# A change to a kernel

A Trainium2 kernel in raw Bass. Each change is traced through the code before it is run; then its result is given, and at the end why.

## The inputs

From the reference program:

~~~python
kernel_name = 'mk_adj_preln_d2_adj_r2_4ba3f4'
_drawn_inputs = setup_inputs
def setup_inputs(seed: int=0):
    np.random.seed(seed)
    _w = jnp.asarray
    def _rec_inputs():
        import jax
        import jax.numpy as jnp
        _gk = jax.random.key(seed)
        x = -0.0005207 + 1.001 * jax.random.normal(jax.random.fold_in(_gk, 1), (4096, 128), jnp.float32)
        _a = jax.random.bernoulli(jax.random.fold_in(_gk, 2), 0.000488281, (4096, 4096))
        adj = _a.astype(jnp.int32)
        return (x, adj)
    x, adj = _rec_inputs()
    def _L0_gnn_setup():
        import jax, jax.numpy as jnp
        import numpy as np
        N, IN_DIM, OUT_DIM = (4096, 128, 128)
        NEG_INF = -1000000000.0
        key = jax.random.key(seed)
        k1, k2, k3, k4 = jax.random.split(key, 4)
        X = jax.random.normal(k1, (N, IN_DIM), dtype=jnp.float32)
        A = jax.random.randint(k2, (N, N), 0, 2).astype(jnp.int32)
        W_fc = jax.random.normal(k3, (IN_DIM, OUT_DIM), dtype=jnp.float32) * (1.0 / np.sqrt(IN_DIM))
        b_fc = jnp.zeros((OUT_DIM,), dtype=jnp.float32)
        w_att = jax.random.normal(k4, (2 * OUT_DIM,), dtype=jnp.float32) * (1.0 / np.sqrt(2 * OUT_DIM))
        b_att = jnp.zeros((), dtype=jnp.float32)
        return {'X': X, 'A': A, 'W_fc': W_fc, 'b_fc': b_fc, 'w_att': w_att, 'b_att': b_att}
    _L0_gnn_all = _L0_gnn_setup()
    _L0_gnn_in = {k: v for k, v in _L0_gnn_all.items() if k in ('W_fc', 'b_fc', 'w_att', 'b_att')}
    del _L0_gnn_all
    def _L1_gnn_setup():
        import jax, jax.numpy as jnp
        import numpy as np
        NUM_HEADS = 4
        ALPHA = 0.2
        NEG_INF = -9000000000000000.0
        LN_EPS = 1e-05
        key = jax.random.key(seed)
        k_x, k_adj, k_W, k_a, k_g, k_b = jax.random.split(key, 6)
        N, Fin, Fout = (2048, 128, 128)
        head_dim = Fout // NUM_HEADS
        x = jax.random.normal(k_x, (N, Fin), dtype=jnp.float32)
        adj = jax.random.randint(k_adj, (N, N), 0, 2, dtype=jnp.int32)
        lim_W = 1.414 * np.sqrt(6.0 / (Fin + Fout))
        W = jax.random.uniform(k_W, (Fin, Fout), jnp.float32, -lim_W, lim_W)
        lim_a = 1.414 * np.sqrt(6.0 / (2 * head_dim + 1))
        a = jax.random.uniform(k_a, (2 * head_dim, 1), jnp.float32, -lim_a, lim_a)
        gamma = jax.random.normal(k_g, (Fout,), dtype=jnp.float32) * 0.1 + 1.0
        beta = jax.random.normal(k_b, (Fout,), dtype=jnp.float32) * 0.1
        return {'x': x, 'adj': adj, 'W': W, 'a': a, 'gamma': gamma, 'beta': beta}
    _L1_gnn_all = _L1_gnn_setup()
    _L1_gnn_in = {k: v for k, v in _L1_gnn_all.items() if k in ('W', 'a', 'gamma', 'beta')}
    del _L1_gnn_all
    return {'x': x, 'adj': adj, 'L0_gnn_W_fc': _L0_gnn_in['W_fc'], 'L0_gnn_b_fc': _L0_gnn_in['b_fc'], 'L0_gnn_w_att': _L0_gnn_in['w_att'], 'L0_gnn_b_att': _L0_gnn_in['b_att'], 'L1_gnn_W': _L1_gnn_in['W'], 'L1_gnn_a': _L1_gnn_in['a'], 'L1_gnn_gamma': _L1_gnn_in['gamma'], 'L1_gnn_beta': _L1_gnn_in['beta']}
def setup_inputs(seed=0):
    import zlib
    import numpy as np
    out = dict(_drawn_inputs(seed))
    spreads = {'L0_gnn_b_fc': (0.0, 0.1)}
    factors = {}
    for name, (base, spread) in spreads.items():
        noise = np.random.default_rng([zlib.crc32(name.encode()), seed]).standard_normal(out[name].shape)
        drawn = base * np.exp(spread * noise) if base else spread * noise
        out[name] = jnp.asarray(drawn.astype(out[name].dtype))
    for name, factor in factors.items():
        out[name] = (out[name] * factor).astype(out[name].dtype)
    return out
~~~

## The kernel

This version passes the check below. Parts that the changes do not touch are left out, as marked.

~~~python
import concourse.bass as bass
from concourse import mybir
from contextlib import ExitStack
def gnn_two_layers(nc, x, adj, w_fc, b_fc, w_att, b_att, w1, a1, gamma, beta, out):
    f32 = mybir.dt.float32
    bf16 = mybir.dt.bfloat16
    f16 = mybir.dt.float16
    f8 = mybir.dt.float8e4
    i32 = mybir.dt.int32
    u32 = mybir.dt.uint32
    u16 = mybir.dt.uint16
    i8 = mybir.dt.int8
# ... lines 13 to 16 left out
    N, D = x.shape
    P = 128
    NB = N // P
    NT = NB // 2
    HEADS = 4
    DH = D // HEADS
    C0 = D + 1
    W0 = 3 * C0 + 1
    C1 = DH + 1
# ... lines 26 to 34 left out
    BANK = 512
    x_v = x.rearrange("(t m p) d -> m t (p d)", m=P, p=2)
    out_v = out.rearrange("(t m p) d -> m t (p d)", m=P, p=2)
# ... lines 38 to 41 left out
    with ctx:
        def sb(name, shape, dt):
            return ctx.enter_context(nc.sbuf_tensor(name, shape, dt))
        def sem(name):
            return ctx.enter_context(nc.semaphore(name))
# ... lines 47 to 71 left out
        arena_b = sb("arena_b", [P, V0_BYTES + GB * DH * 4], u8)
# ... lines 73 to 77 left out
        a1_row = part(arena_b, 20224, [2 * DH], f32)
        ROW_ATT, ROW_FC, ROW_BETA, ROW_A1, ROW_B = 0, 2 * D, 3 * D, 4 * D, 4 * D + 2 * DH
        weight_rows = part(arena_a, 36864, [640], f32)[0:1, :]
        by_att = [part(arena_b, 20480 + n * 1024, [2, D], f32) for n in range(2)]
        by_a1 = part(arena_b, 22528, [2, HEADS, DH], f32)
# ... lines 83 to 88 left out
        v1 = part(arena_b, 0, [GROUPS, 3, C1], bf16)
        v1_bytes = GROUPS * W1 * 2
        res_bytes = GB * 2 * C1 * 4
        res = part(arena_b, v1_bytes, [GB, 2, C1], f32)
        xb = part(arena_b, V0_BYTES, [2, 2, D], f32)
        units = [arena_a[:, 16384 + n * 4096:16384 + (n + 1) * 4096] for n in range(6)]
        at_b = v1_bytes + res_bytes
        units += [arena_b[:, at_b + n * 4096:at_b + (n + 1) * 4096] for n in range(RING - 6)]
        unit_i8 = [v.bitcast(i8).rearrange("p (i b) -> p i b", b=2) for v in units]
        unit_u16 = [v.bitcast(u16) for v in units]
        unit_u32 = [v.bitcast(u32) for v in units]
        unit_f8 = [v.bitcast(f8).rearrange("p (i b) -> p i b", b=2) for v in units]
        arena_d = sb("arena_d", [P, 2 * E0 * 4], u8)
        wx0 = part(arena_d, 0, [E0], f32)
        bias0 = part(arena_d, E0 * 4, [E0], f32)
        ac = part(arena_d, 0, [HEADS, 2, NB], f32)
        spare = sb("spare", [P, 2 * P + E1 + D], f32)
        ident, ones = spare[:, 0:P], spare[:, P:2 * P]
        wx1, hsum0 = spare[:, 2 * P:2 * P + E1], spare[:, 2 * P + E1:2 * P + E1 + D]
        lone_rows = spare[:, 0:GB * DH].rearrange("p (n c) -> p n c", c=DH)
        ident_h = sb("ident_h", [P, P], f16)
# ... lines 110 to 115 stand in the diff
        hT = cent_hT[:, 2 * D:4 * D].rearrange("p (k d) -> p k d", k=2)
        prods = [v.rearrange("p (j b c) -> p j b c", b=2, c=C1) for v in (late[:, :], cent_hT[:, :])]
        stats = sb("stats", [P, 2, 6], f32)
        mv = sb("mv", [P, NB, 2], f32)
        std = sb("std", [P, NB], f32)
        rstd = sb("rstd", [P, NB], f32)
        bd = sb("bd", [P, HEADS, NB, 2], f32)
        nsj = sb("nsj", [P, HEADS, NB], f32)
        lone = sb("lone", [P, NB], f32)
        fac = sb("fac", [P, NB], f32)
        wj = sb("wj", [P, NB], f32)
        small = sb("small", [P, 16], f32)
        columns = sb("columns", [P, 8], f32)
        eps, neg_half, max_neg, batt = [columns[:, k:k + 1] for k in range(4)]
# ... lines 130 to 136 stand in the diff
        si_flat = [part(arena_d, 4 * D, [HEADS * GB], f32),
                   agg[:, :, :].rearrange("p k c -> p (k c)")[:, 0:HEADS * GB]]
        siT = [part(arena_d, 0, [P], f32)[0:HEADS * GB, :], hsum0[0:HEADS * GB, :]]
        ps = ctx.enter_context(nc.psum_tensor("ps", [P, 8 * BANK], f32))
        ps_words = [ps[:, k * BANK:(k + 1) * BANK].bitcast(f16) for k in range(2)]
        ps_codes = [ps[:, k * BANK:(k + 1) * BANK].bitcast(u16) for k in range(2)]
        ps_l0 = [[ps[:, (2 + 2 * u + k) * BANK:(2 + 2 * u + k) * BANK + W0] for k in range(2)]
                 for u in range(2)]
        ps_l0_pair = [ps[:, (2 + 2 * u) * BANK:(4 + 2 * u) * BANK].rearrange("p (k c) -> p k c", k=2)
                      for u in range(2)]
        ps_t = ps[:, 6 * BANK:6 * BANK + 2 * D].rearrange("p (k c) -> p k c", k=2)
        ps_p = ps[:, 7 * BANK:7 * BANK + 2 * E1].rearrange("p (k c) -> p k c", k=2)
        ps_t2 = [ps_t, ps[:, 4 * BANK:4 * BANK + 2 * D].rearrange("p (k c) -> p k c", k=2)]
        ps_p2 = [ps_p, ps[:, 5 * BANK:5 * BANK + 2 * E1].rearrange("p (k c) -> p k c", k=2)]
        hT2 = [hT[:, :, :], cent[:, :, :]]
        ps_si = [ps[0:HEADS * GB, at:at + P] for at in (6 * BANK + 2 * D, 2 * BANK)]
        ps_rows = [ps[:, 2 * BANK:2 * BANK + 4 * D], ps[:, 3 * BANK:3 * BANK + 2 * DH + 1]]
        ps_colsum = ps[:, 6 * BANK + P:6 * BANK + P + D]
        ps_acc = ps[:, :].rearrange("p (b c) -> p b c", c=BANK)
        waits_passed = sem("waits_passed")
        X_LOADS = 4
# ... lines 158 to 199 left out
        x1_made = sem("x1_made")
# ... lines 201 to 212 left out
        bexp_in = sem("bexp_in")
# ... lines 214 to 216 left out
        exps_made = sem("exps_made")
# ... lines 218 to 227 left out
        q_used = sem("q_used")
        rest_used = sem("rest_used")
        bank_done = sem("bank_done")
        bank_read = sem("bank_read")
# ... lines 232 to 254 left out
        o_norm = sem("o_norm")
        o_gam = sem("o_gam")
        o_gam_dve = sem("o_gam_dve")
        o_made = sem("o_made")
        o_made_dve = sem("o_made_dve")
        o_out = sem("o_out")
        NU = NT
        BANKS = 8
# ... lines 263 to 270 left out
        OG = 4
        NOG = NB // OG
        FIRST_GROUPS, POOL_GROUPS, VECTOR_GROUPS, SHARED_GROUPS = (0, 1, 2), (3,), (4,), (5, 6, 7)
# ... lines 274 to 285 left out
        def mean_variance(dve, raw, done, first, count, steps):
# ... lines 287 to 290 left out
            nc.vector.tensor_tensor(total, even, odd, ALU.add).then_inc(done, 1)
            nc.vector.tensor_tensor(var, raw[:, :, 2], raw[:, :, 5], ALU.add).then_inc(done, 1)
            dve.wait_ge(done, steps + 3)
            nc.vector.tensor_scalar(mean, total, 0.5, None, ALU.mult).then_inc(done, 1)
            nc.vector.tensor_tensor(gap2, gap, gap, ALU.mult).then_inc(done, 1)
            nc.vector.tensor_scalar(var, var, 1.0 / D, None, ALU.mult).then_inc(done, 1)
            dve.wait_ge(done, steps + 6)
            nc.vector.scalar_tensor_tensor(out=var, in0=gap2, scalar=0.25, in1=var,
                                           op0=ALU.mult, op1=ALU.add).then_inc(done, 1)
# ... lines 300 to 321 left out
        def v1_quarter(q, js=slice(0, QB)):
# ... lines 323 to 325 left out
        def v1_product(eng, waiter, h, q):
            prod4, _, _ = v1_quarter(q)
            js = slice(q * QB, (q + 1) * QB)
# ... lines 329 to 331 left out
            bd_h = bd[:, h, js, :]
            eng.tensor_copy(prod4[:, :, :, DH], bd_h)
            rows = hx[:, js, h * DH:(h + 1) * DH]
            eng.tensor_tensor(prod4[:, :, :, 0:DH], rows.unsqueeze(2).to_broadcast([P, QB, 2, DH]),
                              bd_h.unsqueeze(3).to_broadcast([P, QB, 2, DH]), ALU.mult)\
# ... lines 337 to 345 left out
        def v1_high(act, h, q):
            _, prod, dst = v1_quarter(q)
            act.wait_ge(v1_prod, h * NQ + q + 1)
            if h > 0:
                act.wait_ge(rest_used, (h - 1) * (2 * NU) + NU + (q + 1) * (QB // 2) + 2)
# ... lines 351 to 355 left out
        def o_rows(n):
            return hx[:, n * OG:(n + 1) * OG, 0:D]
        def o_x1_rows(n):
            return o_x1_half[n // (NOG // 2)][:, n % (NOG // 2) * OG:(n % (NOG // 2) + 1) * OG, :]
        block = ctx.enter_context(nc.Block())
        @block.sync
        def _(sp):
            for n in range(X_LOADS):
                ts = slice(n * NT // X_LOADS, (n + 1) * NT // X_LOADS)
                sp.dma_start(xin.rearrange("p (t q) d -> p t (q d)", q=2)[:, ts], x_v[:, ts]).then_inc(x_in[n], 16)
            def masks_read(t, q):
                if q == 0:
                    sp.wait_ge(masked_act, t)
                else:
                    at = DVE_Q.index(q)
                    sp.wait_ge(masked, t * len(DVE_Q) + at + 1 - len(DVE_Q))
            def body(t):
                for q in range(4):
                    if not isinstance(t, int) or t > 0:
                        masks_read(t, q)
                    sp.dma_start(stage[q], adj_v[t, q // 2][:, (q % 2) * HALF:(q % 2 + 1) * HALF])\
                      .then_inc(adj_in[q], 16)
            sp.wait_ge(w_in, 16 * 6)
# ... lines 379 to 381 left out
            with sp.Fori(2, NT // 2) as half:
                body(half * 2)
                body(half * 2 + 1)
            si_v = si_dram.rearrange("(g h b) m -> h g (b m)", h=HEADS, g=2)
            def rows(h, g):
                sp.dma_start(srow[g], si_v[h, g].partition_broadcast(P)).then_inc(srow_in[g], 16)
            def first_rows(g):
                masks_read(NT, g)
                sp.wait_ge(siT_made, g + 1)
                n = HEADS * GB
                sp.dma_start(si_dram[g * n:(g + 1) * n], siT[g]).then_inc(si_out[g], 16)
                sp.wait_ge(si_out[g], 16)
# ... lines 394 to 396 left out
            def row_free(w):
                sp.wait_ge(cmp_act, (w + 1) * NU)
                sp.wait_ge(cmp_dve, w * DVE_CMPS + len(units_of(w)))
                sp.wait_ge(rest_used, w * NU + NU - 2 + 2)
            for w in range(2, 2 * HEADS):
                row_free(w - 2)
                rows(w // 2, w % 2)
            sp.wait_ge(v1_made, HEADS * NQ)
            sp.dma_start(gam, gamma.partition_broadcast(P)).then_inc(gb_in, 16)
            for u in range(2):
                sp.wait_ge(x1_stored[u], 16 * (NT // 2))
            for g in range(2):
                row_free(2 * HEADS - 2 + g)
                sp.dma_start(o_x1_half[g].rearrange("p (t q) d -> p t (q d)", q=2),
                             x1_dram[:, g * (GB // 2):(g + 1) * (GB // 2)]).then_inc(o_x1[g], 16)
            def store(n):
                sp.dma_start(out_v[:, n * (OG // 2):(n + 1) * (OG // 2)],
                             o_x1_rows(n).rearrange("m (t p) d -> m t (p d)", p=2)).then_inc(o_out, 16)
            for n in FIRST_GROUPS:
                sp.wait_ge(o_made_dve, n + 1)
                store(n)
# ... lines 418 to 427 stand in the diff
            nc.gpsimd.memset(ident_h[:, :], 0.0).then_inc(zeros, 1)
            nc.gpsimd.memset(ones[:, :], 1.0).then_inc(consts, 1)
            nc.gpsimd.memset(eps[:, :], EPS).then_inc(consts, 1)
            nc.gpsimd.memset(neg_half[:, :], -0.5).then_inc(consts, 1)
            pool.wait_ge(zeros, 2)
            for m in (ident, ident_h):
                nc.gpsimd.affine_select(out=m[:, :], in_=m[:, :], compare_op=ALU.not_equal, fill=1.0,
                                        base=0, pattern=[[-1, P]], channel_multiplier=1).then_inc(consts, 1)
            nc.gpsimd.memset(pair_sum[:, :, :], 0.0).then_inc(pair_steps, 1)
            def keep_rows(s):
                v = s % 2
                pool.wait_ge(cent_made, NT + s + 1)
                nc.gpsimd.tensor_tensor(xb[:, v], xb[:, v], bet[:, :].unsqueeze(1).to_broadcast([P, 2, D]), ALU.add)\
                    .then_inc(x1_beta, 1)
                pool.wait_ge(x1_beta, s + 1)
                pool.dma_start(x1_dram[:, s], flat(xb[:, v])).then_inc(x1_stored[v], 16)
                if s + 2 < NT:
                    pool.wait_ge(x1_stored[v], 16 * (s // 2 + 1))
                    pool.dma_start(flat(xb[:, v]), x_v[:, s + 2]).then_inc(xb_in[v], 16)
            pool.wait_ge(rows_made, 5)
            for s in range(2):
                pool.dma_start(flat(xb[:, s]), x_v[:, s]).then_inc(xb_in[s], 16)
            for t in range(NT):
                pool.wait_ge(h0_made, t + 1)
                pool.wait_ge(pair_steps, t + 1)
                nc.gpsimd.tensor_tensor(pair_sum[:, :, :], pair_sum[:, :, :], hx[:, 2 * t:2 * t + 2, 0:D], ALU.add)\
                    .then_inc(pair_steps, 1)
            pool.wait_ge(colsum_read, 1)
            nc.gpsimd.memset(colsum[:, :], 0.0).then_inc(colsum_steps, 1)
            pool.wait_ge(colsum_steps, 1)
# ... lines 458 to 463 stand in the diff
                    pool.wait_ge(colsum_steps, B + 2)
            def add_adjacency(h, g, n):
                u = (2 * h + g) * NU + n
                pool.wait_ge(q_used, u + 3)
                pool.dma_start(unit_u16[slot(u)], adj_word[:, n, g * HALF:(g + 1) * HALF],
                               accum_op=ALU.add).then_inc(rest_in[slot(u)], 16)
            def summing(h, g):
                pool.wait_ge(bank_read, (2 * h + g + 1) * BANKS + 1)
            def rows_for_lone(h, g):
                if h + g > 0:
                    pool.wait_ge(head_out, 2 * h + g)
                nc.gpsimd.tensor_tensor(lone_rows, lone[:, g * GB:(g + 1) * GB].unsqueeze(2).to_broadcast([P, GB, DH]),
                                        hsum1[:, h:h + 1, 0:DH].to_broadcast([P, GB, DH]), ALU.mult)\
                    .then_inc(lone_made, 1)
            for h in range(HEADS):
                for g in range(2):
                    for n in range(NU):
                        if n not in FLIPPED:
                            add_adjacency(h, g, n)
                    summing(h, g)
# ... lines 484 to 491 left out
            pool.wait_ge(bank_read, 2 * HEADS * BANKS + 1)
            for k, n in enumerate(POOL_GROUPS):
                pool.wait_ge(o_norm, n + 1)
                nc.gpsimd.tensor_tensor(o_rows(n), o_rows(n), gam[:, :].unsqueeze(1).to_broadcast([P, OG, D]),
                                        ALU.mult).then_inc(o_gam, 1)
                pool.wait_ge(o_gam, k + 1)
                nc.gpsimd.tensor_tensor(o_x1_rows(n), o_rows(n), o_x1_rows(n), ALU.add).then_inc(o_made, 1)
        @block.scalar
        def _(act):
            act.dma_start(wx0[:, 0:D], w_fc).then_inc(w_in, 16)
            for at, n, vector in ((ROW_ATT, 2 * D, w_att), (ROW_FC, D, b_fc), (ROW_BETA, D, beta),
                                  (ROW_A1, 2 * DH, a1.rearrange("n o -> (n o)")), (ROW_B, 1, b_att)):
# ... lines 504 to 521 left out
            for to, of in ((att_row, ps_rows[0][:, 0:2 * D]), (bias0[:, 0:D], ps_rows[0][:, 2 * D:3 * D]),
                           (bet, ps_rows[0][:, 3 * D:4 * D]), (a1_row, ps_rows[1][:, 0:2 * DH]),
                           (batt, ps_rows[1][:, 2 * DH:2 * DH + 1])):
# ... lines 525 to 534 left out
            for t in range(NT):
                if t < NT // 2:
                    for B in (NT + 2 * t, NT + 2 * t + 1):
                        last = nc.scalar.activation(xin[:, B, :], xin[:, B, :], ACT.Relu,
                                                    bias=neg_mean[:, B:B + 1])
# ... lines 540 to 550 left out
            def cast_high(c):
                js = slice(c * CH, (c + 1) * CH)
                act.wait_ge(v0_scaled, c + 1)
                nc.scalar.activation(v0_parts[:, js, 0, :], hx[:, js, 0:C0], ACT.Copy).then_inc(v0_high, 1)
            def cast_middle(c):
                js = slice(c * CH, (c + 1) * CH)
# ... lines 557 to 600 left out
            def deviation(g):
                blk = slice(g * GB, (g + 1) * GB)
# ... lines 603 to 608 left out
            def compare_unit(h, g, n):
                u = (2 * h + g) * NU + n
                if user_before(u) is not None:
                    act.wait_ge(rest_used, user_before(u) + 3)
# ... lines 613 to 620 left out
            for half in range(2, NT // 2 - 1):
                body(half * 2, 0, True, True)
                body(half * 2 + 1, 1, True, True)
# ... lines 624 to 633 left out
                act.wait_ge(rstd_made, s + 1)
                for k in range(2):
                    nc.scalar.activation(row(hx, 2 * s + k), ps_p[:, k, :], ACT.Copy,
                                         scale=rstd[:, 2 * (s % 2) + k:2 * (s % 2) + k + 1]).then_inc(h1_made, 1)
            deviation0(NT - 3)
            act.wait_ge(q_made, 2)
            act.wait_ge(srow_in[0], 16)
            act.wait_ge(masked, NT * len(DVE_Q))
            compare_unit(0, 0, 0)
            turned_rows(NT - 3)
            deviation0(NT - 2)
            compare_unit(0, 0, 1)
            compare_unit(0, 0, 2)
            projected_rows(NT - 3)
            turned_rows(NT - 2)
            projected_rows(NT - 2)
            compare_unit(0, 0, 3)
            deviation0(NT - 1)
            turned_rows(NT - 1)
            nc.scalar.activation(columns[:, 6:7], eps[:, :], ACT.Exp).then_inc(exp_table, 1)
            projected_rows(NT - 1)
# ... lines 655 to 661 stand in the diff
            compare_block(0, 0, 4, 1).then_inc(cmp_act, 1)
            act.wait_ge(si_out[0], 16)
            act.wait_ge(aexp_in, 2)
            for k, t_k in enumerate((t_b, t_c)):
                nc.scalar.activation(ac[:, :, k, :], t_k, ACT.Exp).then_inc(exps_made, 1)
            act.wait_ge(nsj_late, 1)
            for h in range(HEADS):
                for g in range(2):
                    if h + g > 0:
                        act.wait_ge(srow_in[g], h * 16 + 16)
                    for jj in range(PAIRS):
                        at = (2 * h + g) * PAIRS + jj
                        if at * 2 > EARLY:
                            compare_unit(h, g, 2 * jj)
                        if at in EARLY_MIDDLES:
                            v1_middle(act, *V1_MIDDLES[at])
                        if at * 2 + 1 > EARLY:
                            compare_unit(h, g, 2 * jj + 1)
                        if at in V1_MIDDLES and at not in EARLY_MIDDLES:
                            v1_middle(act, *V1_MIDDLES[at])
                        if at in V1_HIGHS:
                            v1_high(act, *V1_HIGHS[at])
            def normalise(g, groups):
# ... lines 685 to 690 stand in the diff
            deviation(0)
            normalise(0, FIRST_GROUPS + POOL_GROUPS)
            deviation(1)
            normalise(1, SHARED_GROUPS)
        @block.vector
        def _(dve):
            for b in range(NB):
                if b % (NB // X_LOADS) == 0:
                    dve.wait_ge(x_in[b // (NB // X_LOADS)], 16)
                nc.vector.bn_stats(raw0[:, b, :], xin[:, b, :]).then_inc(stats_made, 1)
            dve.wait_ge(stats_made, NB)
            mean_variance(dve, raw0, aggr_made, 0, NB, 0)
            dve.wait_ge(aggr_made, 7)
            nc.vector.tensor_scalar(neg_mean, mv[:, :, 0], -1.0, None, ALU.mult).then_inc(neg_mean_made, 1)
            def centre(t):
                for B in (2 * t, 2 * t + 1):
                    last = nc.vector.tensor_scalar(xin[:, B, :], xin[:, B, :], mv[:, B, 0:1], 0.0,
                                                   ALU.subtract, ALU.max)
                last.then_inc(cent_made, 2)
            centre(0)
            dve.wait_ge(w_in, 16 * 6)
            dve.wait_ge(rows_made, 5)
            att = att_row.rearrange("p (k d) -> p k d", k=2)
            nc.vector.tensor_tensor(by_att[0], wx0[:, 0:D].unsqueeze(1).to_broadcast([P, 2, D]), att, ALU.mult)\
# ... lines 715 to 717 left out
            nc.vector.tensor_reduce(wx0[:, D:E0], by_att[0], AX, ALU.add).then_inc(wx_made, 1)
            for t in range(2, NT // 2):
                centre(t)
            nc.vector.tensor_tensor(by_att[1], bias0[:, 0:D].unsqueeze(1).to_broadcast([P, 2, D]), att, ALU.mult)\
                .then_inc(wx_products, 1)
            dve.wait_ge(wx_products, 2)
            nc.vector.tensor_reduce(bias0[:, D:E0], by_att[1], AX, ALU.add).then_inc(bias_made, 1)
# ... lines 725 to 728 left out
            def compare(t, q):
# ... lines 730 to 732 left out
                nc.vector.tensor_scalar(mask[q], stage[q], 0.0, -0.5, ALU.is_gt, ALU.add, saturate=False).then_inc(masked, 1)
            def scaled(t, u):
                dve.wait_ge(proj_done, t + 1)
                for k in range(2):
                    last = nc.vector.scalar_tensor_tensor(
                        out=row(hx, t * 2 + k, slice(0, E0)), in0=ps_p2[u][:, k, 0:E0],
                        scalar=rstd[:, bass.ds(t * 2 + k, 1)], in1=bias0[:, :], op0=ALU.mult, op1=ALU.add)
                last.then_inc(h0_made, 1)
            first_block = {1: 1, 3: 2, 5: 3}
            def score_weights():
                dve.wait_ge(w1_in, 16)
                nc.vector.tensor_tensor(
                    by_a1, wx1[:, 0:D].rearrange("p (h d) -> p h d", d=DH).unsqueeze(1).to_broadcast([P, 2, HEADS, DH]),
                    a1_row.rearrange("p (k d) -> p k d", k=2).unsqueeze(2).to_broadcast([P, 2, HEADS, DH]),
                    ALU.mult).then_inc(wx_products, 1)
                dve.wait_ge(wx_products, 3)
                nc.vector.tensor_reduce(wx1[:, D:E1].rearrange("p (k h) -> p k h", k=2), by_a1, AX, ALU.add)\
# ... lines 750 to 758 left out
            nc.vector.tensor_scalar(fac[:, :], hx[:, :, D], batt[:, :], None, ALU.add).then_inc(fac_steps, 1)
            dve.wait_ge(max_row, 1)
            nc.vector.reduce_max(small[0:1, 2:3], ps[0:1, 5 * BANK:5 * BANK + P], AX).then_inc(max_one, 1)
            dve.wait_ge(max_all, 1)
            nc.vector.tensor_scalar(max_neg[:, :], ps[:, 7 * BANK:7 * BANK + 1], -1.0, None, ALU.mult)\
# ... lines 764 to 774 left out
            def scale_rows(c):
                js = slice(c * CH, (c + 1) * CH)
                dve.wait_ge(pair_steps, 1 + (c + 1) * (CH // 2))
                nc.vector.tensor_tensor(hx[:, js, 0:C0], hx[:, js, 0:C0],
                                        wj[:, js].unsqueeze(2).to_broadcast([P, CH, C0]), ALU.mult)\
                    .then_inc(v0_scaled, 1)
            def take_high(c):
                js = slice(c * CH, (c + 1) * CH)
# ... lines 783 to 785 left out
            def make_low(c):
                js = slice(c * CH, (c + 1) * CH)
# ... lines 788 to 807 left out
            def compare_second(h, g, jj, k):
                u = h * (2 * NU) + g * NU + jj * 2 + k
                if user_before(u) is not None:
                    dve.wait_ge(rest_used, user_before(u) + 3)
                j = jj * 4 + 2 * k + 1
                nc.vector.tensor_scalar(unit_i8[slot(u)][:, :, 1], srow[g], nsj[:, h, j:j + 1],
                                        float(ONE), ALU.is_gt, ALU.mult).then_inc(cmp_dve, 1)
# ... lines 815 to 822 left out
            def take(t, u, has0, has2, has3, half):
                s, v = t - 2, 1 - u
                two = bass.ds(t * 2 - 4, 2)
                def made(k):
                    dve.wait_ge(epi, t * EPI + (k - 2 * EPI))
                def step_sum():
                    dve.wait_ge(l0_done, t * 2 - 2)
                    nc.vector.tensor_reduce(
                        agg[:, :, :], ps_l0_pair[u][:, :, 0:3 * C0].rearrange("p k (s c) -> p k c s", s=3),
                        AX, ALU.add).then_inc(epi, 1)
                    nc.vector.tensor_scalar(lone[:, two], ps_l0_pair[u][:, :, W0 - 1], 0.0, None, ALU.is_equal)\
                        .then_inc(l0_read, 1)
                def step_weight():
                    made(1)
                    nc.vector.tensor_tensor(small[:, 0:2], agg[:, :, D], fac[:, two], ALU.mult).then_inc(epi, 1)
                def step_count():
                    made(2)
                    dve.wait_ge(l0_read, t - 1)
                    nc.vector.scalar_tensor_tensor(out=small[:, 2:4], in0=lone[:, two], scalar=float(N),
                                                   in1=small[:, 0:2], op0=ALU.mult, op1=ALU.add)\
                        .then_inc(epi, 1)
                def step_reciprocal():
                    made(3)
                    nc.vector.reciprocal(small[:, 4:6], small[:, 2:4]).then_inc(epi, 1)
                def step_factors():
                    made(4)
                    nc.vector.tensor_tensor(small[:, 6:8], fac[:, two], small[:, 4:6], ALU.mult)
                    nc.vector.tensor_tensor(small[:, 8:10], lone[:, two], small[:, 4:6], ALU.mult)\
                        .then_inc(epi, 1)
                def step_rows():
                    made(5)
                    dve.wait_ge(xb_in[u], half * 16)
                    for k in range(2):
                        last = nc.vector.scalar_tensor_tensor(
                            out=xb[:, u, k, :], in0=agg[:, k, 0:D], scalar=small[:, 6 + k:7 + k],
                            in1=xb[:, u, k, :], op0=ALU.mult, op1=ALU.add)
                    last.then_inc(epi, 1)
                def step_lone_rows():
                    made(6)
                    for k in range(2):
                        last = nc.vector.scalar_tensor_tensor(
                            out=xb[:, u, k, :], in0=hsum0[:, :], scalar=small[:, 8 + k:9 + k],
                            in1=xb[:, u, k, :], op0=ALU.mult, op1=ALU.add)
                    last.then_inc(x1_made, 1)
                def step_statistics():
                    dve.wait_ge(x1_made, t - 1)
# ... lines 869 to 920 left out
            def thresholds(blocks):
                return nc.vector.tensor_scalar(nsj[:, :, blocks], sj[:, :, blocks], -1.0, None, ALU.mult)
            for half in range(2, NT // 2):
                take(half * 2, 0, True, True, True, half)
                if half == NT // 2 - 2:
                    flatten_si(0)
                    thresholds(slice(0, GB)).then_inc(q_made, 2)
                take(half * 2 + 1, 1, True, True, True, half)
            take(NT, 0, False, True, True, NT // 2)
            dve.wait_ge(q_made, 2)
            dve.wait_ge(srow_in[0], 16)
            dve.wait_ge(masked, NT * len(DVE_Q))
            compare_second(0, 0, 0, 1)
            keep_near(0, 0, 0, 0)
            keep_near(0, 0, 0, 1)
            take(NT + 1, 1, False, True, True, NT // 2)
            take(NT + 2, 0, False, False, True, NT // 2 + 1)
            keep_near(0, 0, 1, 0)
            compare_second(0, 0, 1, 1)
            dve.wait_ge(h1_made, 2 * NT)
            nc.vector.reduce_max(max4[:, :], sj, AX).then_inc(tr_max, 1)
            flatten_si(1)
            dve.wait_ge(tr_pe, 1)
            nc.vector.reduce_max(small[0:HEADS, 0:1], ps[0:HEADS, 6 * BANK:6 * BANK + P], AX)\
                .then_inc(tr_steps, 1)
            dve.wait_ge(tr_steps, 1)
            nc.vector.tensor_scalar(diag4[:, :], ident[0:HEADS, 0:HEADS], small[0:HEADS, 0:1], None, ALU.mult)\
                .then_inc(tr_diag, 1)
            dve.wait_ge(tr_pe, 2)
            nc.vector.tensor_copy(max4[:, :], ps[:, 7 * BANK:7 * BANK + HEADS]).then_inc(tr_steps, 1)
# ... lines 951 to 961 stand in the diff
                row_max = xb[:, 0].rearrange("p k d -> p (k d)")[:, 0:HEADS * NB].rearrange("p (h j) -> p h j", j=NB)
                dve.wait_ge(x1_stored[0], 16 * (NT // 2))
                nc.vector.scalar_tensor_tensor(out=row_max, in0=t_b, scalar=SLOPE, in1=t_b, op0=ALU.mult,
                                               op1=ALU.max).then_inc(tr_steps, 1)
                dve.wait_ge(tr_steps, 4)
                nc.vector.scalar_tensor_tensor(out=t_c, in0=t_b, scalar=SLOPE, in1=row_max, op0=ALU.mult,
                                               op1=ALU.subtract).then_inc(aexp_in, 1)
                dve.wait_ge(aexp_in, 1)
                nc.vector.tensor_tensor(t_b, t_b, row_max, ALU.subtract).then_inc(aexp_in, 1)
            def flip_far(h, g, n):
                u = (2 * h + g) * NU + n
                if n not in FLIPPED:
                    return
                dve.wait_ge(q_used, u + 3)
                nc.vector.tensor_tensor(unit_u32[slot(u)], unit_u32[slot(u)], adjacency(g, n // 2, n % 2),
                                        ALU.bitwise_xor).then_inc(rest_made, 1)
            def sums(h, g):
                if h + g > 0:
                    dve.wait_ge(head_out, h * 2 + g)
                for n in range(BANKS):
                    if n < BANKS - 1:
                        dve.wait_ge(bank_done, h * (2 * BANKS - 2) + g * (BANKS - 1) + n + 1)
                    else:
                        dve.wait_ge(rest_used, h * (2 * NU) + (g + 1) * NU + 2)
                    nc.vector.tensor_reduce(
                        res[:, 2 * n:2 * n + 2].rearrange("p a b c -> p (a b) c"),
                        ps_acc[:, n, 0:4 * W1].rearrange("p (a s c) -> p a c s", s=3, c=C1), AX, ALU.add)\
                        .then_inc(bank_read, 1)
# ... lines 990 to 993 left out
            def fin_factors(h, g):
                dve.wait_ge(bank_read, (2 * h + g + 2) * BANKS)
                dve.wait_ge(exps_made, 4)
                factors = ac[:, h, :, g * GB:(g + 1) * GB].rearrange("p k n -> p n k")
                nc.vector.tensor_tensor(res, res, factors.unsqueeze(3).to_broadcast([P, GB, 2, C1]), ALU.mult)\
                    .then_inc(fin_steps, 1)
            def fin_both(h, g):
                fin_done(2 * h + g, 1)
                nc.vector.tensor_tensor(near, near, far, ALU.add).then_inc(fin_steps, 1)
            def fin_den(h, g):
                fin_done(2 * h + g, 2)
                nc.vector.scalar_tensor_tensor(out=head_den, in0=lone[:, g * GB:(g + 1) * GB], scalar=float(N),
                                               in1=near[:, :, DH], op0=ALU.mult, op1=ALU.add)\
                    .then_inc(fin_steps, 1)
            def fin_reciprocal(h, g):
                fin_done(2 * h + g, 3)
                nc.vector.reciprocal(head_rden, head_den).then_inc(fin_steps, 1)
            def fin_add_lone(h, g):
                dve.wait_ge(lone_made, 2 * h + g + 1)
                nc.vector.tensor_tensor(near[:, :, 0:DH], near[:, :, 0:DH], lone_rows, ALU.add)\
                    .then_inc(fin_steps, 1)
            def fin_rows(h, g):
                fin_done(2 * h + g, 5)
                dve.wait_ge(v1_prod, (h + 1) * NQ)
                nc.vector.tensor_tensor(hx[:, g * GB:(g + 1) * GB, h * DH:(h + 1) * DH], near[:, :, 0:DH],
                                        head_rden.unsqueeze(2).to_broadcast([P, GB, DH]), ALU.mult)\
                    .then_inc(head_out, 1)
            def half_quarter(n):
                _, prod, dst = v1_quarter(0, slice(n * 4, n * 4 + 4))
                nc.vector.tensor_copy(dst[:, :, 0, :], prod).then_inc(v1_half, 1)
                dve.wait_ge(v1_half, 4 * n + 1)
                nc.vector.tensor_tensor(prod, prod, dst[:, :, 0, :], ALU.subtract).then_inc(v1_half, 1)
                dve.wait_ge(v1_half, 4 * n + 2)
                nc.vector.tensor_copy(dst[:, :, 1, :], prod).then_inc(v1_half, 1)
                dve.wait_ge(v1_half, 4 * n + 3)
                nc.vector.tensor_tensor(dst[:, :, 2, :], prod, dst[:, :, 1, :], ALU.subtract)\
# ... lines 1030 to 1035 stand in the diff
            def second_half():
                half_quarter(1)
            def row_statistics(g, rows):
                for n in rows:
                    last = nc.vector.bn_stats(o_raw[:, n, :], hx[:, g * GB + n, 0:D])
                return last
            def scales(g):
                blk = slice(g * GB, (g + 1) * GB)
                dve.wait_ge(o_std, g + 1)
                nc.vector.reciprocal(rstd[:, blk], std[:, blk]).then_inc(o_rstd, 1)
                dve.wait_ge(o_rstd, g + 1)
                nc.vector.scalar_tensor_tensor(out=o_bias[:, blk], in0=mv[:, blk, 0], scalar=-1.0,
                                               in1=rstd[:, blk], op0=ALU.mult, op1=ALU.mult)\
                    .then_inc(o_bias_made, 1)
            def pair(h, g, jj):
                w = 2 * h + g
                at = w * PAIRS + jj
                before = ((h, 0) if g else (h - 1, 1)) if h + g > 0 else None
                if jj == 0:
                    dve.wait_ge(srow_in[g], h * 16 + 16)
                if at == 3:
                    for n in range(2):
# ... lines 1058 to 1148 left out
            def scaled_rows(n):
                nc.vector.tensor_tensor(o_rows(n), o_rows(n), gam[:, :].unsqueeze(1).to_broadcast([P, OG, D]),
                                        ALU.mult).then_inc(o_gam_dve, 1)
            def finished_rows(n, k):
                dve.wait_ge(o_gam_dve, k)
                nc.vector.tensor_tensor(o_x1_rows(n), o_rows(n), o_x1_rows(n), ALU.add).then_inc(o_made_dve, 1)
            def first_group(k):
                n = FIRST_GROUPS[k]
                dve.wait_ge(o_norm, n + 1)
                scaled_rows(n)
                finished_rows(n, k + 1)
# ... lines 1160 to 1171 left out
            fin_add_lone(H, 1)
            fin_rows(H, 1)
            dve.wait_ge(head_out, 2 * HEADS)
            row_statistics(1, range(GB)).then_inc(o_stats, 1)
            dve.wait_ge(o_stats, 2)
            mean_variance(dve, o_raw, o_aggr, GB, GB, 7)
            scales(1)
            dve.wait_ge(o_x1[1], 16)
            made = len(FIRST_GROUPS)
            for n in VECTOR_GROUPS:
                for B in range(n * OG, (n + 1) * OG):
                    last = nc.vector.scalar_tensor_tensor(out=hx[:, B, 0:D], in0=hx[:, B, 0:D],
                                                          scalar=mv[:, B, 0:1], in1=gam[:, :],
                                                          op0=ALU.subtract, op1=ALU.mult)
                made += 1
                last.then_inc(o_gam_dve, 1)
                dve.wait_ge(o_gam_dve, made)
                for B in range(n * OG, (n + 1) * OG):
                    to = o_x1_rows(n)[:, B - n * OG, :]
                    last = nc.vector.scalar_tensor_tensor(out=to, in0=hx[:, B, 0:D],
                                                          scalar=rstd[:, B:B + 1], in1=to,
# ... lines 1193 to 1202 stand in the diff
            def flip(t, u, rows_of, read):
                if t < NT // 2:
                    pe.wait_ge(cent_made, 2 * (t + 1))
                elif t < NT:
                    pe.wait_ge(cent_act, t + 1 - NT // 2)
                else:
                    pe.wait_ge(cent_made, t + 1)
                if read > 0:
                    pe.wait_ge(hT_made, read)
                for k in range(2):
                    last = nc.tensor.transpose(ps_t2[u][:, k, :], rows_of(k), ident[:, :])
                last.then_inc(cent_T, 1)
            def project(t, u, w, cols):
                pe.wait_ge(hT_made, t + 1)
                for k in range(2):
                    last = nc.tensor.matmul(ps_p2[u][:, k, 0:cols], hT2[u][:, k, :], w[:, 0:cols],
                                            start=True, stop=True)
                last.then_inc(proj_done, 1)
            def turn(B, halves=(0, 1)):
                for hf in halves:
                    n = 2 * B + hf
                    t, q = B // 2, 2 * (B % 2) + hf
# ... lines 1225 to 1235 left out
            for to, at, n in ((ps_rows[0], 0, 4 * D), (ps_rows[1], ROW_A1, 2 * DH + 1)):
# ... lines 1237 to 1251 left out
            nc.tensor.matmul(ps[0:1, 5 * BANK:5 * BANK + P], small[:, 0:1], ident[:, :],
                             start=True, stop=True).then_inc(max_row, 1)
            pe.wait_ge(max_one, 1)
            nc.tensor.matmul(ps[:, 7 * BANK:7 * BANK + 1], ones[0:1, :], small[0:1, 2:3],
                             start=True, stop=True).then_inc(max_all, 1)
            def aggregate(B, chunks=range(NCH)):
                s = B // 2
                pe.wait_ge(adj_kept, 2 * B + 2)
                if B % 2 == 0 and s >= 2:
                    pe.wait_ge(l0_read, s - 1)
                for c in chunks:
                    if s < 2:
                        pe.wait_ge(v0_made, c + 1)
                    for J in range(c * CH, (c + 1) * CH):
                        last = nc.tensor.matmul(ps_l0[s % 2][B % 2], adj_f8[:, J // 2, B * P:(B + 1) * P, J % 2],
# ... lines 1267 to 1281 left out
            for c in range(NCH):
# ... lines 1283 to 1286 left out
                for B in range(2 if c < 4 else 3 if c < 5 else 4):
                    aggregate(B, [c])
# ... lines 1289 to 1294 left out
                if c == 3:
                    pe.wait_ge(pair_steps, NT + 1)
                    for k in range(2):
                        last = nc.tensor.matmul(ps_colsum, ones[:, :], pair_sum[:, k, :], start=(k == 0), stop=(k == 1))
# ... lines 1299 to 1320 left out
            nc.tensor.matmul(ps[0:HEADS, 6 * BANK:6 * BANK + P], max4[:, :], ident[:, :],
# ... lines 1322 to 1324 left out
            nc.tensor.matmul(ps[:, 7 * BANK:7 * BANK + HEADS], ones[0:HEADS, :], diag4[:, :],
                             start=True, stop=True).then_inc(tr_pe, 1)
            pe.wait_ge(colsum_steps, NB + 1)
            for k, grants in enumerate((q_used, rest_used)):
                at = 5 * BANK + k * (D // 2)
                nc.tensor.matmul(ps[:, at:at + D // 2], ones[:, :], colsum[:, k * (D // 2):(k + 1) * (D // 2)],
# ... lines 1331 to 1341 left out
            def near_first(h, g):
                pe.wait_ge(q_made, (2 * h + g) * NU + 4)
                for n in range(GB):
                    if n % 2 == 0:
                        pe.wait_ge(bank_read, (2 * h + g) * BANKS + n // 2 + 1)
# ... lines 1347 to 1361 left out
            def far_unit(h, g, jj, k):
# ... lines 1363 to 1366 left out
                last.then_inc(rest_used, 1)
            def far_last(h, g):
                for k in range(2):
                    far_ready((2 * h + g) * NU + NU - 2 + k)
                for n in range(GB):
# ... lines 1372 to 1374 left out
                    if n == GB - 1:
                        last.then_inc(rest_used, 2)
# ... lines 1377 to 1402 left out
def kernel(**inputs):
# ... lines 1404 to 1415 left out
    for i, (shape, dtype) in enumerate(_OUTS):
# ... lines 1417 to 1422 left out
~~~

## The check

Each version is built for the chip and then run in the instruction-level simulator with its race detector on. The run must end, and the outputs must be finite and agree with the reference within bounds. A version can fail by a data race, a semaphore race, a deadlock, NaN or inf, wrong values, a read of memory that it has not written, or a refusal by the build. The simulator fills memory that was never written with NaN and refuses most reads of bytes that still belong to an earlier tile.

## Change 1, to the kernel above

~~~diff
--- before.py
+++ after.py
@@ -110,6 +110,7 @@
         hsum1 = sb("hsum1", [P, HEADS, C1], f32)
         late = sb("late", [P, 2 * QB * C1], f32)
         gam, bet = late[:, 0:D], late[:, D:2 * D]
+        colsum = gam
         agg = late[:, 2 * D:2 * D + 2 * C0].rearrange("p (k c) -> p k c", k=2)
         cent_hT = sb("cent_hT", [P, 2 * QB * C1], f32)
         cent = cent_hT[:, 0:2 * D].rearrange("p (k d) -> p k d", k=2)
@@ -130,7 +131,6 @@
         max4 = sb("max4", [P, HEADS], f32)
         diag4 = sb("diag4", [HEADS, HEADS], f32)
         pair_sum = bd[:, :, :, :].rearrange("p h j k -> p (h j k)").rearrange("p (k d) -> p k d", d=D)
-        colsum = bd[:, :, :, :].rearrange("p h j k -> p (h j k)")[:, 0:D]
         t_a = cent[:, 0, :].rearrange("p (h b) -> p h b", b=NB)
         t_b = cent[:, 1, :].rearrange("p (h b) -> p h b", b=NB)
         t_c = hT[:, 0, :].rearrange("p (h b) -> p h b", b=NB)
@@ -418,10 +418,15 @@
             for k, n in enumerate(POOL_GROUPS):
                 sp.wait_ge(o_made, k + 1)
                 store(n)
-            for k, n in enumerate(VECTOR_GROUPS + SHARED_GROUPS):
-                sp.wait_ge(o_made_dve, len(FIRST_GROUPS) + k + 1)
-                store(n)
-            sp.wait_ge(o_out, 16 * NOG)
+            sp.wait_ge(o_made_dve, len(FIRST_GROUPS) + 1)
+            store(VECTOR_GROUPS[0])
+            for k, n in enumerate(SHARED_GROUPS):
+                for half in range(2):
+                    sp.wait_ge(o_made_dve, len(FIRST_GROUPS) + 2 * k + half + 2)
+                    rows_2 = o_x1_rows(n)[:, half * (OG // 2):(half + 1) * (OG // 2), :]
+                    sp.dma_start(out_v[:, n * (OG // 2) + half], rows_2.rearrange("m p d -> m (p d)"))\
+                      .then_inc(o_out, 16)
+            sp.wait_ge(o_out, 16 * (NOG + len(SHARED_GROUPS)))
         @block.gpsimd
         def _(pool):
             nc.gpsimd.memset(ident[:, :], 0.0).then_inc(zeros, 1)
@@ -458,6 +463,8 @@
             for s in range(NT):
                 keep_rows(s)
                 pool.wait_ge(h1_made, 2 * s + 2)
+                if s == NT - 2:
+                    pool.wait_ge(x1_made, NT)
                 for B in (2 * s, 2 * s + 1):
                     nc.gpsimd.tensor_tensor(colsum[:, :], colsum[:, :], row(hx, B, slice(0, D)), ALU.add)\
                         .then_inc(colsum_steps, 1)
@@ -655,7 +662,6 @@
             act.wait_ge(transposed, 4 * NT)
             compare_block(0, 0, 4, 0)
             act.wait_ge(bexp_in, 1)
-            act.wait_ge(rest_used, 2)
             for k, slope in enumerate((1.0, SLOPE)):
                 nc.scalar.activation(bd[:, :, :, k], t_a, ACT.Exp, scale=slope).then_inc(exps_made, 1)
             copy_si(1)
@@ -685,6 +691,8 @@
                 act.wait_ge(o_bias_made, g + 1)
                 for n in groups:
                     for B in range(n * OG, (n + 1) * OG):
+                        if n in SHARED_GROUPS and B == n * OG + OG // 2:
+                            last.then_inc(o_norm, 1)
                         last = nc.scalar.activation(hx[:, B, 0:D], hx[:, B, 0:D], ACT.Identity,
                                                     scale=rstd[:, B:B + 1], bias=o_bias[:, B:B + 1])
                     last.then_inc(o_norm, 1)
@@ -951,11 +959,12 @@
             dve.wait_ge(tr_steps, 2)
             wide = max4[:, :].unsqueeze(2).to_broadcast([P, HEADS, NB])
             nc.vector.tensor_tensor(t_a, sj, wide, ALU.subtract).then_inc(bexp_in, 1)
-            dve.wait_ge(rest_used, 2)
-            nc.vector.tensor_copy(hsum1[:, :, 0:DH], ps[:, 5 * BANK:5 * BANK + D]
-                                  .rearrange("p (h d) -> p h d", d=DH)).then_inc(bank_read, BANKS)
             thresholds(slice(GB, NB)).then_inc(nsj_late, 1)
             dve.wait_ge(nsj_late, 1)
+            def row_sums():
+                dve.wait_ge(rest_used, 2)
+                nc.vector.tensor_copy(hsum1[:, :, 0:DH], ps[:, 5 * BANK:5 * BANK + D]
+                                      .rearrange("p (h d) -> p h d", d=DH)).then_inc(bank_read, BANKS)
             def row_exponents():
                 nc.vector.tensor_tensor(t_b, si, wide, ALU.add).then_inc(tr_steps, 1)
                 dve.wait_ge(tr_steps, 3)
@@ -1030,6 +1039,7 @@
                     .then_inc(v1_half if n == 0 else v1_made, 1)
             def first_quarter():
                 dve.wait_ge(x1_beta, NT)
+                row_sums()
                 v1_product(nc.vector, dve, 0, 0)
                 dve.wait_ge(v1_prod, 1)
                 half_quarter(0)
@@ -1193,10 +1203,16 @@
                                                           op0=ALU.mult, op1=ALU.add)
                 last.then_inc(o_made_dve, 1)
             for k, n in enumerate(SHARED_GROUPS):
-                dve.wait_ge(o_norm, NOG // 2 + k + 1)
-                made += 1
-                scaled_rows(n)
-                finished_rows(n, made)
+                for half in range(2):
+                    two = slice(half * (OG // 2), (half + 1) * (OG // 2))
+                    dve.wait_ge(o_norm, NOG // 2 + 2 * k + half + 1)
+                    made += 1
+                    nc.vector.tensor_tensor(o_rows(n)[:, two], o_rows(n)[:, two],
+                                            gam[:, :].unsqueeze(1).to_broadcast([P, OG // 2, D]), ALU.mult)\
+                        .then_inc(o_gam_dve, 1)
+                    dve.wait_ge(o_gam_dve, made)
+                    nc.vector.tensor_tensor(o_x1_rows(n)[:, two], o_rows(n)[:, two], o_x1_rows(n)[:, two], ALU.add)\
+                        .then_inc(o_made_dve, 1)
         @block.tensor
         def _(pe):
             pe.wait_ge(consts, 5)
~~~

### Trace

1. The hunks, in order.
 - a) `colsum` becomes `gam`, which is `late[:, 0:D]`, instead of the first D floats of `bd`.
 - b) SP stores each shared group in two halves. New `o_made_dve` thresholds, new `o_out` total.
 - c) Pool gains `pool.wait_ge(x1_made, NT)` at `s == NT - 2`.
 - d) Act loses `act.wait_ge(rest_used, 2)` before writing `bd`.
 - e) Act adds an `o_norm` increment in the middle of each shared group.
 - f) The `hsum1` copy, with its `rest_used` wait and its `bank_read` increment of 8, moves into `row_sums()`, called in `first_quarter` after the `x1_beta` wait.
 - g) DVE handles the shared groups in halves of two blocks.

2. Sizes. N=4096, D=128, so NB=32, NT=16, NOG=8. HEADS=4, DH=32, C1=33, C0=129. With QB=8, `late` has 2·8·33=528 floats: `gam` 0..127, `bet` 128..255, `agg` 256..513. `prods[0]` is all of `late`. Shape [P, 128] suits `colsum[:, :]` and the PE slices `colsum[:, k*64:(k+1)*64]`. Pool touches only SBUF there.

3. Is `colsum` written before it is read? `nc.gpsimd.memset(colsum[:, :], 0.0)` raises `colsum_steps`, and Pool waits for 1 before adding. `colsum` and `gam` name the same bytes. The printed earlier users of `late` are `bet` and `agg`, both disjoint from 0..127. `si_flat[1]` lies in `agg`, also disjoint. The left-out lines could hold another view, but none is printed.

4. Who overwrites `late[:, 0:D]` next? `v1_product(nc.vector, dve, 0, 0)` writes `prods[0]`, if `v1_quarter(0)` selects it. PE reads `colsum` in two matmuls after `pe.wait_ge(colsum_steps, NB + 1)`, the second granting `rest_used`. `row_sums()` runs first and waits `rest_used` 2. Matmuls complete in program order, so both reads are over. PE's wait for 33 covers the memset and all 32 adds. `bet` is still read by Pool in `keep_rows`; `dve.wait_ge(x1_beta, NT)` covers the last of those reads.

5. The real `gam` arrives by `sp.dma_start(gam, ...)` after `sp.wait_ge(v1_made, HEADS * NQ)`. That follows every product in `late`, and the first product follows the colsum matmuls. No stale sum can land on gamma.

6. Act now writes `bd` earlier. Old contents: `pair_sum`, read by PE in `ps_colsum` at c == 3. Act waits `bexp_in`, raised by DVE after `tr_steps` 2, which follows `tr_pe` 2. The PE matmul that raises `tr_pe` stands after the `ps_colsum` matmuls in the PE stream, so the reads of `pair_sum` are complete. PE had itself waited `pair_steps` NT+1, so Pool's writes are behind it. With `colsum` gone from `bd`, nothing else there needs `rest_used`.

7. What else did Act's removed wait cover? `copy_si(1)` writes `siT[1]`, which is in `hsum0`; DVE reads `hsum0` in `step_lone_rows`. DVE raises `bexp_in` after `h1_made` 2·NT; the last rows of h1 depend on statistics that wait for `x1_made`. Those reads are complete.
 Act's later units could reach the arena_b ring slots, which may touch the start of `xb` and so `row_max`. Act still waits `aexp_in` 2, raised after `x1_stored[0]` and after the last use of `row_max`, before any unit past EARLY. That closes it independently of `rest_used`.

8. Can the new Pool wait block? At s=14 Pool waits `x1_made` 16, raised at take t=17. There, `xb_in[1]` must reach 8·16=128. The loads for s=1,3,...,15 are eight, and the last is issued in `keep_rows(13)`, already past. The printed DVE steps before that point (`l0_done`, `l0_read`, `srow_in[0]`, `masked`) do not need Pool's adds of s=14 or its store of s=15. `srow_in[0]` depends on the first half of the scores only. Its store for s=14 is issued before the wait, in `keep_rows(14)`. No cycle.

9. Can the moved `bank_read` block? `near_first(0, 0)` waits `bank_read` 1 through 8, all supplied by the single increment of 8. `row_sums` needs `rest_used` 2, which needs Pool's 33 colsum steps, needing `h1_made` 32, already awaited by DVE. PE performs these matmuls before `near_first`. Could DVE wait on a near unit before `first_quarter`? `flip_far` needs `q_used` at least 3, a near result, which needs V1 values that `first_quarter` begins. The call site is left out, but near work could not precede V1 before either. The move adds no dependency backwards on the printed lines.

10. PSUM bank 5. The colsum result now stays there longer. PE's first near write to banks 0 to 7 is gated by `bank_read`, bank 5 by threshold 6, so it cannot overwrite or collide with the DVE copy. `sums(0, 0)` raises the count from 8 on, and its consumers use thresholds of at least 9: `summing(0, 0)` waits 9, so Pool's read of `hsum1` follows the copy.

11. `thresholds(slice(GB, NB))` moves ahead of the `hsum1` copy. It reads `sj` after `h1_made` 2·NT and writes a half of `nsj` not used earlier. `nsj_late` is unchanged.
 The DVE stretch between the old and new places works on `sj` and `nsj`. PE's pending colsum matmul reads `ones` and `late[:, 0:D]`, neither touched.

12. Act's `o_norm`: `normalise(0, ...)` gives 4. In group 5, at B=22 the increment goes on `last`, the activation of B=21, and B=23 gets the next, so 5 and 6; group 7 ends with 10. DVE waits `NOG // 2 + 2 * k + half + 1`: 5, 6, then 7, 8, then 9, 10. ScalarE is strict FIFO as the Trainium skill's PSUM page states, and engine-attached increments fire on completion, so each pair is ready. `last` is assigned before B=22 in each group.

13. DVE counts. `made` is 3, then 4 after VECTOR_GROUPS, then 5 to 10. Each `o_gam_dve` wait equals the multiplications issued so far, so add follows multiply. Operand shapes are [P, 2, 128] throughout. `o_made_dve` reaches 3+1+6=10.

14. SP counts. The vector group waits 4. Shared halves wait `3 + 2k + half + 2`: 5, 6, 7, 8, 9, 10, matching. `out_v[:, n*2 + half]` is [128, 256]; `rows_2` is blocks 2·half and 2·half+1, flattened to 256, the same pairing as `(t p) d`. The DMAs number 3+1+1+6=11, and `16 * (8 + 3)` is 11 completions.

15. Weighing: every count and overlap traced closes. The riskiest new access is the Pool sum in `late[:, 0:D]` beside the V1 product that overwrites it, closed by `dve.wait_ge(rest_used, 2)` inside `row_sums`. The remaining risk lies in hidden views of `late` and the hidden call site of `first_quarter`. The forecast is a pass.

Verdict before the run: it passes the check (chance of passing: 86 in 100).

### Result

The version passed the check. It also gave the right result on a Trainium2 chip.

## Why change 1 passed

A near version failed with a data race:

~~~text
RaceCondition: Single-core race (core 0)
WRITE(bd) without proper synchronization with prior op READ(bd) which is PE instruction #1675, but this WRITE is only synchronized with PE instructions through #1674.
Prior Instruction I-5531 :  PE Matmult out=[dt.float32@ps_set+2560:[[4096, 128], [1, 64]]] in=[dt.float32@bd_set:[[256, 128], [1, 64]], dt.float32@spare_set+128:[[520, 128], [1, 128]]] start_tensor_calc=True stop_tensor_calc=True tile_size=(128, 128) tile_position=(0, 0)  update:S[q_used]+=2
[cut]
~~~

From that version to this one:

~~~diff
--- before.py
+++ after.py
@@ -111,4 +111,5 @@
         late = sb("late", [P, 2 * QB * C1], f32)
         gam, bet = late[:, 0:D], late[:, D:2 * D]
+        colsum = gam
         agg = late[:, 2 * D:2 * D + 2 * C0].rearrange("p (k c) -> p k c", k=2)
         cent_hT = sb("cent_hT", [P, 2 * QB * C1], f32)
@@ -131,5 +132,4 @@
         diag4 = sb("diag4", [HEADS, HEADS], f32)
         pair_sum = bd[:, :, :, :].rearrange("p h j k -> p (h j k)").rearrange("p (k d) -> p k d", d=D)
-        colsum = pair_sum[:, 0, :]
         t_a = cent[:, 0, :].rearrange("p (h b) -> p h b", b=NB)
         t_b = cent[:, 1, :].rearrange("p (h b) -> p h b", b=NB)
@@ -1040,6 +1040,6 @@
             def first_quarter():
                 dve.wait_ge(x1_beta, NT)
+                row_sums()
                 v1_product(nc.vector, dve, 0, 0)
-                row_sums()
                 dve.wait_ge(v1_prod, 1)
                 half_quarter(0)
~~~

The easiest break is the place of `colsum`. PE reads it in two matmuls, granting `q_used` and then `rest_used`, so any later write to those bytes must be ordered behind them.

The near version kept `colsum = pair_sum[:, 0, :]`, inside `bd`. Its message names PE #1675 reading `bd_set`, 64 columns, output at `ps_set+2560` (5 × 512, bank 5), with `q_used+=2`: the first colsum matmul. The writer is not named. Likely it is `nc.scalar.activation(bd[:, :, :, k], t_a, ACT.Exp, ...)`. The Act hunk that drops `act.wait_ge(rest_used, 2)` is not in the diff between the two versions, so the near version lacked that wait too. `bexp_in` orders Act only behind the second `tr_pe` matmul, likely #1674. Before change 1 the dropped wait protected `bd`.

Now `colsum = gam`, so the exps overwrite only `pair_sum`. Its PE reads precede the `tr_pe` matmuls, and PE matmuls complete in program order by the Trainium skill's TensorE page. The new danger is `v1_product` writing `late`. `row_sums()` before it executes `dve.wait_ge(rest_used, 2)`, which follows both reads. The near order, product first, with `colsum` in `late` is not run. The deciding rule, from code and message: another engine's write must be ordered behind the last read, here through a semaphore raised by the last reading matmul or a later one.

The trace in hindsight. The forecast was right. Steps 4 and 6 decided it: step 6 cleared the early `bd` write because `colsum` had left those bytes, and step 4 found the wait inside `row_sums()` ahead of the first product. The recounts hold: 33 colsum steps, `x1_made` 16 at t=17, `xb_in[1]` 128, `o_norm` and `o_made_dve` both ending at 10, and 11 stores. Step 7 assumed the body of `copy_si`, and steps 4 and 9 relied on the left-out `v1_quarter` body and call site of `first_quarter`. The pass settles in the simulator the doubts about hidden views of `late` and a blocking call site; the correct chip result agrees for that run.

To carry over. When a scratch buffer is moved so that a wait can be dropped, check both places: that the old bytes have no reader left which only the dropped wait covered, and that the next writer of the new bytes waits for the last matmul reading them.
